# A change to a kernel

A Trainium2 kernel in Tile. Each change is traced through the code before it is run; then its result is given, and at the end why.

## The inputs

The reference program's inputs, by name, type and shape:

~~~text
x: float32 [32, 128, 128]
ctx_1024: float32 [32, 128, 128]
L0_attn_ddlerp_w: float32 [128, 128]
L0_attn_mix_r: float32 [128]
L0_attn_mix_k: float32 [128]
L0_attn_mix_v: float32 [128]
L0_attn_mix_g: float32 [128]
L0_attn_mix_w: float32 [128]
L0_attn_r_w: float32 [128, 128]
L0_attn_k_w: float32 [128, 128]
L0_attn_v_w: float32 [128, 128]
L0_attn_g_w: float32 [128, 128]
L0_attn_w_w: float32 [128, 128]
L0_attn_out_w: float32 [128, 128]
L0_attn_gn_weight: float32 [128]
L0_attn_gn_bias: float32 [128]
L0_xattn_wq_w: float32 [128, 1024]
L0_xattn_wq_b: float32 [1024]
L0_xattn_wk_w: float32 [128, 1024]
L0_xattn_wk_b: float32 [1024]
L0_xattn_wv_w: float32 [128, 1024]
L0_xattn_wv_b: float32 [1024]
L0_xattn_mk: float32 [1, 128, 1024]
L0_xattn_mv: float32 [1, 128, 1024]
L0_xattn_wo_w: float32 [1024, 128]
L0_xattn_wo_b: float32 [128]
L0_ffn_router_w: float32 [8, 128]
L0_ffn_w1: float32 [8, 512, 128]
L0_ffn_b1: float32 [8, 512]
L0_ffn_w2: float32 [8, 128, 512]
L0_ffn_b2: float32 [8, 128]
L1_attn_mask: int32 [2, 256]
L1_attn_Wq: float32 [128, 128]
L1_attn_Wk: float32 [128, 128]
L1_attn_Wv: float32 [128, 128]
L1_attn_gq: float32 [8]
L1_attn_bq: float32 [8]
L1_attn_gk: float32 [8]
L1_attn_bk: float32 [8]
L1_attn_Wo: float32 [128, 128]
L1_attn_bo: float32 [128]
L1_xattn_W_proj: float32 [128, 128]
L1_xattn_b_proj: float32 [128]
L1_ffn_weight: float32 [128, 128]
L1_ffn_bias: float32 [128]
L1_ffn_delta_w: float32 [128, 4]
L1_ffn_delta_act: float32 [1]
~~~

## The kernel

This version passes the check below. Parts that the changes do not touch are left out, as marked.

~~~python
import bisect
import heapq
import math
from contextlib import ExitStack
import numpy as np
import concourse.bass as bass
import concourse.tile as tile
from concourse import mybir
from concourse._compat import with_exitstack
from concourse.masks import make_identity
F32 = mybir.dt.float32
BF16 = mybir.dt.bfloat16
I32 = mybir.dt.int32
AF = mybir.ActivationFunctionType
ALU = mybir.AluOpType
AX = mybir.AxisListType
PSUM = bass.MemoryType.PSUM
P = 128
NB, T, D = 32, 128, 128
SIZES = (2, 2, 2, 4, 4, 4, 4, 4, 4, 2)
FIRST = tuple(sum(SIZES[:g]) for g in range(len(SIZES)))
NG = len(SIZES)
GB = max(SIZES)
assert sum(SIZES) == NB
H, DH = 16, 8
XH, XD = 16, 64
E, FF = 8, 512
NF = FF // P
# ... lines 29 to 31 left out
WINDOW = 64
COLS = {}
for _name, _n in (("mix_r", 1), ("mix_k", 1), ("mix_v", 1), ("mix_g", 1), ("mix_w", 1),
                  ("gn_w", 1), ("gn_b", 1), ("bq", 8), ("bk", 8),
                  ("bv", 8), ("gq", 1), ("lbq", 1), ("gk", 1), ("lbk", 1)):
    _at = sum(n for _, n in COLS.values())
# ... lines 38 to 50 stand in the diff
    def __init__(self, pool, tag, bufs, shape, name, dt=F32):
        self.pool, self.tag, self.bufs, self.shape, self.name, self.dt = pool, tag, bufs, shape, name, dt
        self.ap, self.left, self.held, self.follow = None, 0, False, []
    def __call__(self):
# ... lines 55 to 60 stand in the diff
    SWITCH, KEEP = 0.13, 0.0
    def __init__(self):
        self.ops, self.seen, self.at, self.size = [], {}, 0.0, 1.0
    def op(self, eng, weight, fn, r=(), w=(), land=0.0, at=None, mode=None):
        i = len(self.ops)
        deps, tiles = set(), []
        for keys, write in ((r, False), (w, True)):
            for key in keys:
                key, part = key if isinstance(key, tuple) and isinstance(key[0], (Ring, str)) else (key, None)
# ... lines 70 to 86 left out
        after = [[] for _ in range(n)]
# ... lines 88 to 97 left out
        turns, modes = {}, dict.fromkeys(engines)
# ... lines 99 to 108 left out
        given = dict.fromkeys(turns, 0)
# ... lines 110 to 177 left out
def decoder_kernel(ctx: ExitStack, tc: tile.TileContext, a: dict, out: bass.AP):
    nc = tc.nc
    vec, act, pool, pe, sync = nc.vector, nc.scalar, nc.gpsimd, nc.tensor, nc.sync
    const = ctx.enter_context(tc.tile_pool(name="const", bufs=1))
    ps_big = ctx.enter_context(tc.tile_pool(name="ps_big", bufs=2, space=PSUM))
    ps_one = ctx.enter_context(tc.tile_pool(name="ps_one", bufs=4, space=PSUM))
    loads = []
    layer0 = ExitStack()
    const0 = layer0.enter_context(tc.tile_pool(name="const0", bufs=1))
    def load(name, shape, src, at=0.0, pool=const):
        t = pool.tile(shape, F32, tag=name, name=name)
        loads.append((at, name, t, src))
        return t
    x = []
    xv = a["x"].rearrange("b t d -> t b d")
    ov = out.rearrange("b t d -> t b d")
    for g in range(NG):
        xg = const.tile([P, SIZES[g], D], F32, tag=f"x{g}", name=f"x{g}")
# ... lines 196 to 210 stand in the diff
    wproj = load("wproj", [P, 2, D], a["woT"].rearrange("(c p) n -> p c n", p=P), at=3)
    fw = load("fw", [P, D], a["fw"], at=3)
    fdw = load("fdw", [P, 4], a["fdw"], at=3)
    def col(name, i=0):
        at, n = COLS[name]
        assert i < n
        return cols[:, at + i : at + i + 1]
    def row(name):
        at, n = ROWS[name]
        return rows[:, at : at + n]
    ident = const.tile([P, P], F32, tag="ident", name="ident")
# ... lines 222 to 239 left out
    vec.scalar_tensor_tensor(out=cenp, in0=hmp.unsqueeze(1).to_broadcast([P, DH, H]),
                             scalar=-1.0 / DH, in1=ident.rearrange("p (d h) -> p d h", h=H),
                             op0=ALU.mult, op1=ALU.add)
    center = const.tile([P, H, DH], F32, tag="center", name="center")
    vec.scalar_tensor_tensor(out=center, in0=hm.unsqueeze(2).to_broadcast([P, H, DH]),
                             scalar=-1.0 / DH, in1=ident.rearrange("p (h d) -> p h d", d=DH),
                             op0=ALU.mult, op1=ALU.add)
# ... lines 247 to 259 left out
    pool.iota(rank, pattern=[[-1, E]], base=E, channel_multiplier=0,
              allow_small_or_imprecise_dtypes=True)
    ut = const.tile([P, P], BF16, tag="ut", name="ut")
    pool.memset(ut, 1.0)
    pool.affine_select(out=ut, in_=ut, pattern=[[1, P]], compare_op=ALU.is_ge, fill=0.0,
                       base=-1, channel_multiplier=-1)
    ones16 = const.tile([P, P], BF16, tag="ones16", name="ones16")
    pool.memset(ones16, 1.0)
# ... lines 268 to 281 stand in the diff
    vec.memset(half[:, 1:2], 0.5 * math.exp(-0.5))
    gn2 = const.tile([P, 2], F32, tag="gn2", name="gn2")
    vec.tensor_scalar_mul(gn2[:, 0:1], col("gn_w"), 0.5)
    vec.tensor_scalar_mul(gn2[:, 1:2], col("gn_b"), 0.5)
    bq8 = const.tile([P, 8], F32, tag="bq8", name="bq8")
# ... lines 287 to 291 left out
    plan = None
    def V(weight, fn, r=(), w=()):
        plan.op("DVE", weight, fn, r, w)
    def A(weight, fn, r=(), w=()):
        plan.op("ACT", weight, fn, r, w)
    def G(weight, fn, r=(), w=(), land=0.0):
        plan.op("POOL", weight, fn, r, w, land)
    def M(weight, fn, r=(), w=(), mode=None):
        plan.op("PE", weight, fn, r, w, mode=mode)
    def S(weight, fn, r=(), w=(), land=3.0):
        plan.op("SP", weight, fn, r, w, land)
    def big(name):
        return Ring(ps_big, "big", 2, [P, 2, 512], name)
    def one(shape, name):
        return Ring(ps_one, "one", 4, shape, name)
    def xk(g):
        return f"x{g}"
    small, work = None, None
    def sm(shape, tag, name, bufs=3, dt=F32):
        return Ring(small, tag, bufs, shape, name, dt)
    def wt(shape, tag, name, bufs=2, dt=F32):
        return Ring(work, tag, bufs, shape, name, dt)
    def statistics(g, tag):
        mv = sm([P, SIZES[g], 2], f"{tag}_mv", f"{tag}_mv{g}", 2)
        ve, rstd, off = (sm([P, SIZES[g]], f"{tag}_{n}", f"{tag}_{n}{g}", 2) for n in ("ve", "rstd", "off"))
# ... lines 317 to 322 left out
        size, plan.size = plan.size, 1.0
        for i in range(SIZES[g]):
            V(0.45, moments(i), [(xk(g), i)], [(mv, i)])
        plan.size = size
        V(0.3, lambda: vec.tensor_scalar_add(ve(), mv()[:, :, 1], LN_EPS), [mv], [ve])
        G(1.0, lambda: pool.tensor_tensor(rstd(), ve(), mhalf[:, 0:SIZES[g]], ALU.pow), [ve], [rstd])
        V(0.3, lambda: vec.scalar_tensor_tensor(out=off(), in0=mv()[:, :, 0], scalar=-1.0, in1=rstd(),
                                                op0=ALU.mult, op1=ALU.mult), [mv, rstd], [off])
# ... lines 331 to 341 stand in the diff
        def fn():
            for i in range(SIZES[g]):
                act.activation(xn()[:, i], x[g][:, i], AF.Identity, scale=rstd()[:, i : i + 1],
                               bias=off()[:, i : i + 1])
        A(1.95, fn, [xk(g), rstd, off], [xn])
# ... lines 347 to 361 left out
        for _ in range(3):
            E(4 * weight, step, [var], [y, t])
    def turn4(g, src, view, name):
        ps = one([P, SIZES[g], T], name)
# ... lines 366 to 370 left out
    def turned(g, src, view, name, tag, bufs=2):
        ps = turn4(g, src, view, f"{name}p")
        t = wt([P, SIZES[g], T], tag, name, bufs)
        A(0.6, lambda: act.copy(t(), ps()), [ps], [t])
        return t
# ... lines 376 to 379 left out
    def add_bias(g, name):
        G(1.27, lambda: pool.tensor_add(x[g], x[g], row(name).unsqueeze(1).to_broadcast([P, SIZES[g], D])),
          ["rows"], [xk(g)])
    def project(g, src, w, name, keys=()):
        y_ps = one([P, SIZES[g], D], name)
        def fn():
            for b in range(SIZES[g]):
# ... lines 387 to 393 stand in the diff
    def rwkv(g):
        start, n = plan.at, SIZES[g]
        early = g < 3
        def w(i):
            return rw[:, i, :]
        def ring(tag, name=None, bufs=1, shape=(P, SIZES[g], T)):
            return wt(list(shape), tag, f"{name or tag}{g}", bufs)
        xn = normal(g, "rw")
        xp = ring("xp", shape=(P, SIZES[g], T + 1))
        ps = turn4(g, xn, same, f"rw_xnp{g}")
# ... lines 404 to 415 left out
        dd = ring("dd")
# ... lines 417 to 421 left out
        dx, la, lb = ring("dx"), ring("la"), ring("lb")
# ... lines 423 to 483 left out
        plan.at = start + 0.2 + SIZES[g] / 5
# ... lines 485 to 497 left out
        rstd = sm([P, SIZES[g], H], "gn_rstd", f"gn_rstd{g}", 1)
# ... lines 499 to 509 left out
    def load_ctxT(g, tag):
        t = wt([P, SIZES[g], T], "ctxT", f"{tag}_ctxT{g}")
        S(0.5, lambda: sync.dma_start(out=t(), in_=a["ctxT"][:, FIRST[g] * T : (FIRST[g] + SIZES[g]) * T]
                                      .rearrange("p (b t) -> p b t", t=T)), [], [t])
        return t
    def value_bias():
# ... lines 516 to 524 stand in the diff
            for c in range(8):
                pe.matmul(ps(), rep()[:, c], wo[:, c], start=(c == 0), stop=(c == 7))
        M(2.05, fn, [rep, "wo"], [ps])
        V(0.3, lambda: vec.tensor_add(row("wo_b"), row("wo_b"), ps()), [ps], ["rows"])
    def xattn0(g):
        start, n = plan.at, SIZES[g]
        plan.at = start - 0.95
        cT = load_ctxT(g, "xa")
        plan.at = start - 1.5
        xn = normal(g, "xa")
        xnT = turned(g, xn, same, f"xa_xnT{g}", "xa_xnT", 1)
# ... lines 536 to 588 left out
        plan.at = start + n / 4
        y_ps = one([P, n, D], f"xy{g}")
# ... lines 591 to 593 left out
        size, plan.size = plan.size, 1.0
        for b in range(n):
            M(1.85, lambda b=b: out_proj(b), [*outs, "wo"], [(y_ps, b)])
        plan.size = size
        residual(g, y_ps)
    def slot(g, c, b0, q, k, sums):
        m = f"{g}_{c}_{b0}"
        sc = big(f"sc{m}")
# ... lines 602 to 610 left out
        nm = sm([P, 2, 2], "nm", f"nm{m}")
        V(1.22, lambda: vec.tensor_reduce(nm(), sc().rearrange("p j (b k) -> p j b k", k=2 * T), AX.X,
                                          ALU.max, negate=True), [sc], [nm])
        e = wt([P, 2, 2, 2, T], "e", f"e{m}", 3)
        eT = wt([P, 2, 2, 2, T], "eT", f"eT{m}", 3)
        for par in range(2):
            def exps(par=par):
                for b in range(2):
# ... lines 619 to 625 stand in the diff
                    for b in range(2):
                        pe.transpose(tr()[:, half, b], e()[:, par, b, half], ident)
            M(0.44, turn, [(e, par)], [tr])
            if par:
                A(0.6, lambda tr=tr: act.copy(eT()[:, 1], tr()), [tr], [(eT, 1)])
# ... lines 631 to 653 stand in the diff
                pe.matmul(lg_ps()[:, b], xnT()[:, b], rwt, start=True, stop=True)
        M(0.95, logits, [xnT, "rwt"], [lg_ps])
        def st(shape, tag, dt=F32):
            return sm(shape, tag, f"{tag}{g}", 2, dt)
# ... lines 658 to 671 stand in the diff
                                                op0=ALU.mult, op1=ALU.add), [hot1, lg], [rest])
        m2, hot2 = first_max(rest, 2)
# ... lines 674 to 703 stand in the diff
                plan.at = base + 0.1 * (2 * b + i)
                def scatter(b=b, i=i):
                    at = slots[:, i, b0 + b : b0 + b + 1]
                    pool.tensor_copy(at, place[:, i, b0 + b : b0 + b + 1])
# ... lines 708 to 829 stand in the diff
    NVX = 3
# ... lines 831 to 837 stand in the diff
                                                  start=True, stop=True), [t], [ps2])
            V(0.2, lambda w=w, ps2=ps2: vec.tensor_copy(w, ps2()), [ps2], ["wqkv"])
    vxs = []
    def pad_values():
# ... lines 842 to 849 left out
        xnT = turned(g, normal(g, "sa"), same, f"sa_xnT{g}", "xnT")
# ... lines 851 to 853 left out
        size, plan.size = plan.size, 1.0
# ... lines 855 to 860 left out
        plan.size = size
# ... lines 862 to 865 left out
        E, eng, size = (V, vec, 0.6) if g < LEAD else (G, pool, 1.0)
# ... lines 867 to 892 left out
        xnT = turned(g, normal(g, "wa"), same, f"wa_xnT{g}", "xnT")
        add_bias(g, "b_proj")
        return xnT, cT, hqs, vx, vkey, band
    def attention(m, b, qT, kT, headmask, vx, vkey, mask, o):
        n = plan.at
        plan.at = n - 1.2
        km = wt([P, 4, T], "km", f"km{m}")
# ... lines 900 to 916 left out
        for half in range(2):
            def sc(half=half):
                return scs[half]().rearrange("p j (h k) -> p (j h) k", k=T)
            plan.at = n - 1.2
            nm = sm([P, 8], "nm16", f"nm16_{m}_{half}")
            e = wt([P, 8, T], "e16", f"e16_{m}_{half}", 4)
            V(1.22, lambda nm=nm, sc=sc: vec.tensor_reduce(nm(), sc(), AX.X, ALU.max, negate=True),
# ... lines 924 to 930 stand in the diff
                tr = one([P, 4, T], f"tr16_{m}_{half}_{j}")
                def turn(j=j, tr=tr, e=e):
                    for i in range(4):
                        pe.transpose(tr()[:, i], e()[:, 4 * j + i], ident)
                M(0.44, turn, [e], [tr])
# ... lines 936 to 942 left out
        plan.at = n
# ... lines 944 to 949 left out
        M(0.44, turn_back, [avs], [ot])
        rs = sm([P, H], "rs16", f"rs16_{m}")
        def normalise():
            oh = ot().rearrange("p i (j c) -> p (i j) c", c=VP)
            vec.reciprocal(rs(), oh[:, :, DH])
# ... lines 955 to 963 stand in the diff
            vec.tensor_scalar_max(amax(), amax(), 1e-30)
            vec.tensor_single_scalar(amax().bitcast(I32), amax().bitcast(I32), 0x7F800000, ALU.bitwise_and)
            factor(scale(), amax())
            vec.reciprocal(inv(), scale())
        V(1.3 + 1.0 * w, scales, [src], [amax, scale, inv])
        def inverse():
            pool.tensor_mul(t(), view(src()), bc(inv(), 32))
            pool.tensor_scalar(t(), t(), 6.0, -6.0, ALU.min, ALU.max)
        G(3.6 * w, inverse, [src, inv], [t])
        def steps():
            vec.tensor_single_scalar(c().bitcast(I32), t().bitcast(I32), 0x7F800000, ALU.bitwise_and)
            vec.tensor_scalar(c(), c(), 1.0, 4.0, ALU.max, ALU.min)
        V(0.2 + 1.3 * w, steps, [t], [c])
        def rounds():
            vec.scalar_tensor_tensor(out=t(), in0=c(), scalar=RND, in1=t(), op0=ALU.mult, op1=ALU.add)
            vec.scalar_tensor_tensor(out=t(), in0=c(), scalar=-RND, in1=t(), op0=ALU.mult, op1=ALU.add)
        V(0.3 + 2.0 * w, rounds, [c], [t])
        G(2.5 * w, lambda: pool.tensor_mul(t(), t(), bc(scale(), 32)), [scale], [t])
        return t
    fwt = {}
    def ffn_weights():
        for name, src, n in (("fw_f", fdw, 4), ("fa_f", row("d_act"), 1)):
            f = fwt[name] = const.tile([P, n], F32, tag=name, name=name)
# ... lines 987 to 997 stand in the diff
        V(0.2, lambda: vec.tensor_copy(fwt["T"], ps()), [ps], ["fwqT"])
    def ffn(g):
        xn = normal(g, "ff")
        add_bias(g, "f_b")
# ... lines 1002 to 1008 left out
    plan = Plan()
    with tc.tile_pool(name="small0", bufs=1) as small, tc.tile_pool(name="work0", bufs=1) as work:
        for at, name, t, src in loads:
# ... lines 1012 to 1016 left out
        plan.at = -0.5
        value_bias()
        for g in range(NG):
            plan.at, plan.size = FIRST[g] / 4 - 1.7, SIZES[g] / 4
            rwkv(g)
            if g == 0:
                plan.at, plan.size = 0.3, 1.0
                clear()
            plan.at, plan.size = FIRST[g] / 4, SIZES[g] / 4
# ... lines 1026 to 1043 stand in the diff
            jobs += [("sa", g + 1)] * (g + 1 < NG) + [("wa", g)]
# ... lines 1045 to 1051 stand in the diff
            o = wt([P, SIZES[g], H, DH], "o16", f"{tag}_o{g}")
            plan.size = 1.0
            for b in range(SIZES[g]):
                plan.at = n
# ... lines 1056 to 1065 left out
def _layout(i):
# ... lines 1067 to 1069 left out
    rw = [f["L0_attn_ddlerp_w"].T] + [across(f[f"L0_attn_{n}_w"]).T for n in "kgw"]
    rw += [across(f["L0_attn_out_w"].T), f["L0_attn_r_w"].T, f["L0_attn_v_w"].T]
    c = {f"mix_{m}": f[f"L0_attn_mix_{m}"] for m in "rkvgw"}
    c |= {"gn_w": across(f["L0_attn_gn_weight"]), "gn_b": across(f["L0_attn_gn_bias"]),
# ... lines 1074 to 1080 stand in the diff
        "ctx": f["ctx_1024"],
        "ctxT": f["ctx_1024"].reshape(NB * T, D).T,
# ... lines 1083 to 1088 stand in the diff
        "mkT": f["L0_xattn_mk"][0].T,
        "mv": f["L0_xattn_mv"][0],
        "wo": f["L0_xattn_wo_w"],
        "routerT": f["L0_ffn_router_w"].T,
# ... lines 1093 to 1116 left out
~~~

## The check

Each version is built for the chip and then run in the instruction-level simulator with its race detector on. The run must end, and the outputs must be finite and agree with the reference within bounds. A version can fail by a data race, a semaphore race, a deadlock, NaN or inf, wrong values, a read of memory that it has not written, or a refusal by the build. The simulator fills memory that was never written with NaN and refuses most reads of bytes that still belong to an earlier tile. Tile gives a tile its slot at its first write; tiles of one tag take their slots in the order in which the code first writes them, while other ready work may be reordered; a deadlock over slots is found when the kernel is built.

## Change 1, to the kernel above

~~~diff
--- before.py
+++ after.py
@@ -38,13 +38,16 @@
     COLS[_name] = (_at, _n)
 NCOL = sum(n for _, n in COLS.values())
 ROWS = {}
-for _name, _n in (("bv", XH * XD), ("wo_b", D), ("bo", D), ("b_proj", D), ("f_b", D), ("d_act", 1)):
+for _name, _n in (("wo_b", D), ("bo", D), ("b_proj", D), ("f_b", D), ("d_act", 1)):
     _at = sum(n for _, n in ROWS.values())
     ROWS[_name] = (_at, _n)
 NROW = sum(n for _, n in ROWS.values())
 CAP = NB * T
 BLK = 2 * P
 NBLK = (2 * CAP + E * (BLK - 1)) // BLK
+BLK1 = (2 * FIRST[-1] * T - E * (BLK - 1)) // BLK
+LEVELS = CAP // BLK
+ROW = D + 4
 RW_DD, RW_K, RW_G, RW_W, RW_OUT, RW_R, RW_V = range(7)
 NRW = 7
 class Ring:
@@ -55,6 +58,8 @@
         if self.ap is None:
             self.ap = self.pool.tile(self.shape, self.dt, tag=self.tag, bufs=self.bufs, name=self.name)
         return self.ap
+class Given:
+    space = None
 class Plan:
     HANDOVER = {("PE", "ACT"): 0.2, ("PE", "DVE"): 0.2, ("DVE", "PE"): 0.13, ("DVE", "ACT"): 0.17,
                 ("DVE", "POOL"): 0.2, ("ACT", "DVE"): 0.07, ("ACT", "POOL"): 0.15, ("POOL", "DVE"): 0.05}
@@ -196,15 +201,15 @@
         x.append(xg)
     for g in range(NG):
         loads.append((FIRST[g] / 4 - 1.9, f"x{g}", x[g], xv[:, FIRST[g] : FIRST[g] + SIZES[g], :]))
-    rw = load("rw", [P, NRW, D], a["rw"], at=-1.89, pool=const0)
+    rw = load("rw", [P, NRW, D], a["rw"], at=-1.89)
     cols = const.tile([P, NCOL], F32, tag="cols", name="cols")
     sync.dma_start(out=cols, in_=a["cols"])
-    wk = load("wk", [P, XH * XD], a["wk"], at=-1.0, pool=const0)
-    wv = load("wv", [P, XH * XD], a["wv"], at=-0.97, pool=const0)
-    wq = load("wq", [P, XH * XD], a["wq"], at=-0.98, pool=const0)
+    wk = load("wk", [P, XH * XD], a["wk"], at=-1.0)
+    wv = load("wv", [P, XH * XD], a["wv"], at=-0.97)
+    wq = load("wq", [P, XH * XD], a["wq"], at=-0.98)
     rows = load("rows", [P, NROW], a["rows"].partition_broadcast(P), at=-0.96)
-    mkT = load("mkT", [P, 8, T], a["mkT"].rearrange("(c p) m -> p c m", p=P), at=-0.95, pool=const0)
-    mvx = load("mvx", [P, XH, XD], a["mv"].rearrange("p (h d) -> p h d", d=XD), at=-0.94, pool=const0)
+    mkT = load("mkT", [P, 8, T], a["mkT"].rearrange("(c p) m -> p c m", p=P), at=-0.95)
+    mvx = load("mvx", [P, XH, XD], a["mv"].rearrange("p (h d) -> p h d", d=XD), at=-0.94)
     wo = load("wo", [P, 8, D], a["wo"].rearrange("(c p) n -> p c n", p=P), at=-0.93, pool=const0)
     rwt = load("rwt", [P, E], a["routerT"], at=0.9, pool=const0)
     wqkv = load("wqkv", [P, 3 * D], a["wqkvT"], at=3)
@@ -268,14 +273,31 @@
     region = const.tile([P, 1, E], F32, tag="region", name="region")
     pool.iota(region, pattern=[[CAP, E]], base=0, channel_multiplier=0,
               allow_small_or_imprecise_dtypes=True)
-    blkno = const.tile([1, NBLK, 1], F32, tag="blkno", name="blkno")
-    pool.iota(blkno, pattern=[[1, NBLK]], base=0, channel_multiplier=0,
+    level = const0.tile([P, LEVELS + 1, E], F32, tag="level", name="level")
+    pool.iota(level, pattern=[[1, LEVELS + 1], [0, E]], base=-1, channel_multiplier=0,
+              allow_small_or_imprecise_dtypes=True)
+    expert = const0.tile([P, LEVELS + 1, E], F32, tag="expert", name="expert")
+    pool.iota(expert, pattern=[[0, LEVELS + 1], [1, E]], base=0, channel_multiplier=0,
+              allow_small_or_imprecise_dtypes=True)
+    begins = const0.tile([P, LEVELS + 1, E], F32, tag="begins", name="begins")
+    pool.iota(begins, pattern=[[BLK, LEVELS + 1], [CAP, E]], base=-BLK - E * CAP, channel_multiplier=0,
+              allow_small_or_imprecise_dtypes=True)
+    ones = const0.tile([P, (LEVELS + 1) * E], F32, tag="ones", name="ones")
+    pool.memset(ones, 1.0)
+    turn_no = const0.tile([P, 1], F32, tag="turn_no", name="turn_no")
+    pool.iota(turn_no, pattern=[[0, 1]], base=1, channel_multiplier=1,
+              allow_small_or_imprecise_dtypes=True)
+    token = const0.tile([P, NB], F32, tag="token", name="token")
+    pool.iota(token, pattern=[[T, NB]], base=1, channel_multiplier=1,
               allow_small_or_imprecise_dtypes=True)
     dram = ctx.enter_context(tc.tile_pool(name="dram", bufs=1, space=bass.MemoryType.DRAM))
-    xreg = dram.tile([E * CAP, D], F32, tag="xreg", name="xreg")
-    yblk = dram.tile([NBLK * BLK, D], F32, tag="yblk", name="yblk")
+    xreg = dram.tile([E * CAP + BLK, ROW], F32, tag="xreg", name="xreg")
+    ytok = dram.tile([1 + 2 * NB * T + NBLK * BLK, D], F32, tag="ytok", name="ytok")
+    nobody = const.tile([P, NBLK, 2], F32, tag="nobody", name="nobody")
+    pool.iota(nobody, pattern=[[BLK, NBLK], [P, 2]], base=1 + 2 * NB * T, channel_multiplier=1,
+              allow_small_or_imprecise_dtypes=True)
     spill = {n: dram.tile([P, GB * T], F32, tag=f"spill_{n}", name=f"spill_{n}") for n in "vr"}
-    zero = const0.tile([P, 512], F32, tag="zero", name="zero")
+    zero = const.tile([P, 4 * ROW], F32, tag="zero", name="zero")
     pool.memset(zero, 0.0)
     half = const.tile([P, 2], F32, tag="half", name="half")
     vec.memset(half[:, 0:1], 0.5)
@@ -331,11 +353,11 @@
         return rstd, off
     def normal(g, tag, bufs=1):
         rstd, off = statistics(g, tag)
-        xn = wt([P, SIZES[g], D], f"{tag}_xn", f"{tag}_xn{g}", bufs)
+        xn = wt([P, SIZES[g], ROW if tag == "moe" else D], f"{tag}_xn", f"{tag}_xn{g}", bufs)
         if tag in ("rw", "xa", "moe"):
             def scale():
                 for i in range(SIZES[g]):
-                    pool.tensor_scalar(xn()[:, i], x[g][:, i], rstd()[:, i : i + 1], off()[:, i : i + 1],
+                    pool.tensor_scalar(xn()[:, i, 0:D], x[g][:, i], rstd()[:, i : i + 1], off()[:, i : i + 1],
                                        ALU.mult, ALU.add)
             G(2.0, scale, [xk(g), rstd, off], [xn])
             return xn
@@ -387,7 +409,7 @@
                 pe.matmul(y_ps()[:, b], src()[:, b], w, start=True, stop=True)
         M(1.0, fn, [src, *keys], [y_ps])
         residual(g, y_ps)
-    sel = const0.tile([P, DH, DH, H], F32, tag="sel", name="sel")
+    sel = const.tile([P, DH, DH, H], F32, tag="sel", name="sel")
     for j in range(DH):
         pool.tensor_copy(sel[:, j], ident.rearrange("p (h j) -> p j h", j=DH)[:, j].unsqueeze(1)
                          .to_broadcast([P, DH, H]))
@@ -516,9 +538,10 @@
         ps = one([P, D], "bv_ps")
         bk = cols[:, COLS["bk"][0] : COLS["bk"][0] + 8]
         V(1.2, lambda: vec.tensor_sub(mkT, mkT, bc(bk, T)), [], ["mkT"])
-        rep = wt([P, 8, T], "e", "bv_rep", 3)
+        bvr, rep = wt([P, XH * XD], "e", "bv_row", 3), wt([P, 8, T], "e", "bv_rep", 3)
+        S(1.3, lambda: sync.dma_start(out=bvr(), in_=a["bvrow"].partition_broadcast(P)), [], [bvr], 2.2)
         V(1.2, lambda: vec.tensor_sub(mvx.rearrange("p h d -> p (h d)"), mvx.rearrange("p h d -> p (h d)"),
-                                      row("bv")), ["rows"], ["mvx"])
+                                      bvr()), [bvr], ["mvx"])
         at = COLS["bv"][0]
         G(2.0, lambda: pool.tensor_copy(rep(), bc(cols[:, at : at + 8], T)), [], [rep])
         def fn():
@@ -619,7 +642,7 @@
                     act.activation(e()[:, par, b], sc()[:, par, b * 2 * T : (b + 1) * 2 * T]
                                    .rearrange("p (c k) -> p c k", k=T), AF.Exp, bias=nm()[:, par, b : b + 1],
                                    accum_out=sums()[:, b0 + b, par : par + 1])
-            A(1.37, exps, [sc, nm], [(e, par), (sums, (par, b0))])
+            A(1.37, exps, [sc, nm], [(e, par), (sums, (par, b0)), ("exp", (m, par))])
             tr = one([P, 2, 2, T], f"tr{m}_{par}")
             def turn(par=par, tr=tr):
                 for half in range(2):
@@ -631,23 +654,28 @@
             else:
                 V(0.68, lambda tr=tr: vec.tensor_copy(eT()[:, 0], tr()), [tr], [(eT, 0)])
         return eT
-    wgt = const.tile([P, NB, 2], F32, tag="wgt", name="wgt")
     slots = const.tile([P, 2, NB], I32, tag="slots", name="slots")
     place = const.tile([P, 2, NB], F32, tag="place", name="place")
-    hots = const.tile([P, 2, NB, E], F32, tag="hots", name="hots")
+    code = const.tile([P, NBLK], F32, tag="code", name="code")
+    tab = const.tile([1, 2, NBLK], I32, tag="tab", name="tab")
     taken = const.tile([P, NB + 1, E], BF16, tag="taken", name="taken")
     pool.memset(taken[:, 0], 0.0)
     def clear():
         for e in range(E):
             S(5.0, lambda e=e: sync.dma_start(
                 out=xreg[e * CAP : (e + 1) * CAP, :].rearrange("(p r) d -> p (r d)", p=P)
-                .rearrange("p (a n) -> p a n", n=512),
-                in_=zero.unsqueeze(1).to_broadcast([P, CAP * D // P // 512, 512])), [("scan", (1 + e // 4, 2 * (e % 4)))], [("xzero", e)], 3.0)
+                .rearrange("p (a n) -> p a n", n=4 * ROW),
+                in_=zero.unsqueeze(1).to_broadcast([P, CAP // P // 4, 4 * ROW])),
+              [("scan", (1 + e // 4, 2 * (e % 4)))], [("xzero", e)], 3.0)
+        S(0.5, lambda: sync.dma_start(
+            out=xreg[E * CAP :, :].rearrange("(p r) d -> p (r d)", p=P), in_=zero[:, 0 : BLK // P * ROW]),
+          [("scan", (2, 7))], [("xzero", E)], 3.0)
     scattered = []
     def route(g):
         b0 = FIRST[g]
         xn = normal(g, "moe")
-        xnT = turned(g, xn, same, f"moe_xnT{g}", "moe_xnT", 1)
+        xnT = turned(g, xn, lambda t: t[:, :, 0:D], f"moe_xnT{g}", "moe_xnT", 1)
+        G(0.12, lambda: pool.tensor_copy(xn()[:, :, D + 3], token[:, b0 : b0 + SIZES[g]]), [], [(xn, 3)])
         lg_ps = one([P, SIZES[g], E], f"lg_ps{g}")
         def logits():
             for b in range(SIZES[g]):
@@ -658,14 +686,16 @@
         lg, rest = st([P, SIZES[g], E], "lg"), st([P, SIZES[g], E], "rest")
         V(0.2, lambda: vec.tensor_copy(lg(), lg_ps()), [lg_ps], [lg])
         def first_max(src, i):
-            m, km, hot = st([P, SIZES[g]], f"m{i}"), st([P, SIZES[g]], f"km{i}"), st([P, SIZES[g], E], f"hot{i}")
+            m, hot = st([P, SIZES[g]], f"m{i}"), st([P, SIZES[g], E], f"hot{i}")
+            def km():
+                return xn()[:, :, D + 2]
             def fn():
                 vec.tensor_reduce(m(), src(), AX.X, ALU.max)
                 vec.tensor_tensor(hot(), src(), bc(m(), E), ALU.is_equal)
                 vec.tensor_mul(hot(), hot(), rank.to_broadcast([P, SIZES[g], E]))
                 vec.tensor_reduce(km(), hot(), AX.X, ALU.max)
                 vec.tensor_tensor(hot(), hot(), bc(km(), E), ALU.is_equal)
-            V(0.9, fn, [src], [m, km, hot])
+            V(0.9, fn, [src], [m, (xn, 2), hot])
             return m, hot
         m1, hot1 = first_max(lg, 1)
         V(0.2, lambda: vec.scalar_tensor_tensor(out=rest(), in0=hot1(), scalar=-3e38, in1=lg(),
@@ -674,30 +704,28 @@
         th = st([P, SIZES[g]], "th")
         V(0.2, lambda: vec.tensor_sub(th(), m1(), m2()), [m1, m2], [th])
         A(0.25, lambda: act.activation(th(), th(), AF.Tanh, scale=0.5), [], [th])
-        wa, wb = wgt[:, b0 : b0 + SIZES[g], 0], wgt[:, b0 : b0 + SIZES[g], 1]
         def weights():
-            vec.tensor_scalar(wa, th(), 0.5, 0.5, ALU.mult, ALU.add)
-            vec.tensor_scalar(wb, th(), -0.5, 0.5, ALU.mult, ALU.add)
-        V(0.4, weights, [th], [("wgt", g)])
+            vec.tensor_scalar(xn()[:, :, D], th(), 0.5, 0.5, ALU.mult, ALU.add)
+            vec.tensor_scalar_mul(xn()[:, :, D + 1], th(), -1.0)
+        V(0.4, weights, [th], [(xn, 0)])
         both = st([P, SIZES[g], E], "both", BF16)
         def count():
             vec.tensor_add(both(), hot1(), hot2())
             for b in range(SIZES[g]):
                 vec.tensor_add(taken[:, b0 + b + 1], taken[:, b0 + b], both()[:, b])
-        V(0.8, count, [hot1, hot2], ["taken", both])
+        V(0.8, count, [hot1, hot2] + [f"taken{g - 1}"] * (g > 0), [f"taken{g}", both])
         pl_ps = one([P, SIZES[g], E], f"pl_ps{g}")
         def places():
             pe.matmul(pl_ps(), ut, both(), start=True, stop=False)
             pe.matmul(pl_ps(), ones16, taken[:, b0 : b0 + SIZES[g]], start=False, stop=True)
-        M(0.3, places, [both, "taken"], [pl_ps])
+        M(0.3, places, [both, f"taken{g}"], [pl_ps])
         pl = st([P, SIZES[g], E], "pl")
         V(0.2, lambda: vec.tensor_add(pl(), pl_ps(), region.to_broadcast([P, SIZES[g], E])), [pl_ps], [pl])
         for i, hot in enumerate((hot1, hot2)):
             def find(i=i, hot=hot):
-                vec.tensor_copy(hots[:, i, b0 : b0 + SIZES[g]], hot())
                 vec.tensor_mul(hot(), hot(), pl())
                 vec.tensor_reduce(place[:, i, b0 : b0 + SIZES[g]], hot(), AX.X, ALU.add)
-            V(0.6, find, [pl], [hot, ("hots", (g, i)), ("place", (g, i))])
+            V(0.4, find, [pl], [hot, ("place", (g, i))])
         base = plan.at
         for b in range(SIZES[g]):
             for i in range(2):
@@ -708,122 +736,188 @@
                     d = pool.indirect_dma_start(
                         out=xreg, out_offset=bass.IndirectOffsetOnAxis(ap=at, axis=0),
                         in_=xn()[:, b], in_offset=None)
-                    tc.declare_no_dep(d.ins, group="scatter", reason="rows of their own")
+                    for group in ("scatter", "fetches"):
+                        tc.declare_no_dep(d.ins, group=group, reason="rows of their own")
                     tc.add_to_no_dep_group("scatter", d.ins)
-                    scattered.append(d.ins)
+                    scattered.append((g, d.ins))
                 plan.size = 1.0
                 G(1.25, scatter, [xn, ("place", (g, i)), "xzero"], [("xreg", (g, b, i)), ("slots", (g, b, i))], 2.5)
-    def block_table():
-        n_ps = one([P, E], "n_ps")
-        M(0.2, lambda: pe.matmul(n_ps(), ones16, taken[:, NB], start=True, stop=True), ["taken"], [n_ps])
-        tab = const.tile([1, 2, NBLK], I32, tag="tab", name="tab")
+    def wait_for(d, instructions):
+        for i in instructions:
+            tc.add_manual_dep(d.ins, i.name, mybir.DependencyInfo(
+                mybir.DependencyClass.Sync, mybir.DependencyReason.DATA), reason="all its rows are there")
+    state = {}
+    def block_table(second):
+        n = FIRST[-1] if not second else NB
+        line = [P, LEVELS + 1, E]
+        key = f"tab{int(second)}"
+        n_ps = one([P, E], f"{key}_n")
+        M(0.2, lambda: pe.matmul(n_ps(), ones16, taken[:, n], start=True, stop=True), [f"taken{NG - 1 if second else NG - 2}"], [n_ps])
         def st(shape, tag, dt=F32):
-            return const.tile(shape, dt, tag=tag, name=tag)
-        end = st([P, 1, E + 1], "end")
-        def blocks():
-            nb_i = st([P, E], "nb_i", I32)
-            vec.tensor_scalar_add(nb_i, n_ps(), BLK - 1.0)
-            vec.tensor_single_scalar(nb_i, nb_i, BLK.bit_length() - 1, ALU.arith_shift_right)
-            vec.memset(end[:, :, 0:1], 0.0)
-            vec.tensor_copy(end[:, 0, 1:], nb_i)
-            for e in range(1, E):
-                vec.tensor_add(end[:, :, e + 1 : e + 2], end[:, :, e + 1 : e + 2], end[:, :, e : e + 1])
-            ends = end[0:1, :, 1:].to_broadcast([1, NBLK, E])
-            past = st([1, NBLK, E], "past")
-            vec.tensor_tensor(past, blkno.to_broadcast([1, NBLK, E]), ends, ALU.is_ge)
-            ex = st([1, NBLK], "ex")
-            vec.tensor_reduce(ex, past, AX.X, ALU.add)
-            vec.tensor_scalar_min(ex, ex, E - 1.0)
-            vec.tensor_mul(past, past, ends)
-            first = st([1, NBLK], "first")
-            vec.tensor_reduce(first, past, AX.X, ALU.max)
-            vec.tensor_sub(first, blkno[:, :, 0], first)
-            vec.tensor_scalar_mul(first, first, float(BLK))
-            vec.scalar_tensor_tensor(out=first, in0=ex, scalar=float(CAP), in1=first, op0=ALU.mult, op1=ALU.add)
-            vec.tensor_scalar_mul(ex, ex, float(P))
-            vec.tensor_copy(tab[:, 0], first)
-            vec.tensor_copy(tab[:, 1], ex)
-        V(4.5, blocks, [n_ps], ["tab", "end"])
-        def results():
-            move = st([P, 1, E], "move")
-            vec.tensor_scalar_mul(move, end[:, :, 0:E], float(BLK))
-            vec.tensor_sub(move, move, region)
-            hv = hots.rearrange("p i b e -> p (i b) e")
-            vec.tensor_mul(hv, hv, move.to_broadcast([P, 2 * NB, E]))
-            by = st([P, 2 * NB], "by")
-            vec.tensor_reduce(by, hv, AX.X, ALU.add)
-            vec.tensor_add(by, by, place.rearrange("p i b -> p (i b)"))
-            vec.tensor_copy(slots.rearrange("p i b -> p (i b)"), by)
-        V(2.5, results, ["end", "hots", "place"], ["slots", "hots"])
-        return tab
-    def expert_block(j, tab):
+            return const0.tile(shape, dt, tag=f"{key}_{tag}", name=f"{key}_{tag}")
+        def blocks_of(name, more):
+            t, f = st([P, E], f"{name}i", I32), st([P, 1, E], name)
+            vec.tensor_scalar_add(t, n_ps(), more)
+            vec.tensor_single_scalar(t, t, BLK.bit_length() - 1, ALU.arith_shift_right)
+            vec.tensor_copy(f[:, 0], t)
+            return f
+        valid, count, hit = (sm(line, f"tab_{t}", f"{key}_{t}", 1) for t in ("valid", "count", "hit"))
+        col = st([P, 3], "col")
+        def find():
+            lv = level[:, 1:]
+            if not second:
+                state["full"] = full = blocks_of("full", 0.0)
+                state["taken"] = st([P, LEVELS, E], "taken")
+                vec.memset(valid()[:, 0:1], 0.0)
+                vec.tensor_tensor(valid()[:, 1:], lv, full.to_broadcast([P, LEVELS, E]), ALU.is_lt)
+            else:
+                full, some = state["full"], blocks_of("some", BLK - 1.0)
+                v, w = valid()[:, 1:], hit()[:, 1:]
+                vec.tensor_tensor(valid()[:, 0:1], some, full, ALU.is_gt)
+                vec.tensor_tensor(v, lv, some.to_broadcast([P, LEVELS, E]), ALU.is_lt)
+                vec.tensor_sub(v, v, state["taken"])
+                vec.tensor_tensor(w, lv, full.to_broadcast([P, LEVELS, E]), ALU.is_equal)
+                vec.tensor_mul(w, w, valid()[:, 0:1].to_broadcast([P, LEVELS, E]))
+                vec.tensor_sub(v, v, w)
+                vec.scalar_tensor_tensor(out=begins[:, 0:1], in0=full, scalar=float(BLK), in1=begins[:, 1:2],
+                                         op0=ALU.mult, op1=ALU.add)
+            vec.tensor_tensor_scan(count().rearrange("p k e -> p (k e)"), ones,
+                                   valid().rearrange("p k e -> p (k e)"), 0.0, ALU.mult, ALU.add)
+            if not second:
+                vec.scalar_tensor_tensor(out=state["taken"], in0=count()[:, 1:], scalar=float(BLK1), in1=valid()[:, 1:],
+                                         op0=ALU.is_le, op1=ALU.mult)
+            vec.scalar_tensor_tensor(out=hit(), in0=count(), scalar=turn_no[:, 0:1], in1=valid(),
+                                     op0=ALU.is_equal, op1=ALU.mult)
+            for i, of in enumerate((begins, expert)):
+                vec.tensor_mul(count(), hit(), of)
+                vec.tensor_reduce(col[:, i : i + 1], count(), AX.XY, ALU.add)
+            vec.tensor_scalar_add(col[:, 0:1], col[:, 0:1], float(E * CAP))
+            vec.tensor_scalar(col[:, 2:3], col[:, 1:2], -1.0, float(E), ALU.mult, ALU.add)
+            vec.tensor_scalar_mul(col[:, 1:2], col[:, 1:2], float(P))
+        V(5.5, find, [n_ps, f"{key}_first"], [valid, count, hit, f"{key}_col"])
+        wide = wt([P, 3, P], "raw", f"{key}_wide", 2)
+        V(0.6, lambda: [vec.tensor_scalar_mul(wide()[:, i], ident, col[:, i : i + 1]) for i in range(3)],
+          [f"{key}_col"], [wide])
+        ps = one([P, 3, P], f"{key}_ps")
+        M(0.7, lambda: pe.matmul(ps().rearrange("p i n -> p (i n)"), ones[:, 0:P], wide().rearrange("p i n -> p (i n)"),
+                                 start=True, stop=True), [wide], [ps])
+        j0, m = (BLK1, NBLK - BLK1) if second else (0, BLK1)
+        def keep():
+            vec.tensor_copy(tab[:, :, j0 : j0 + m], ps()[0:1, 0:2, 0:m])
+            vec.tensor_copy(code[:, j0 : j0 + m], ps()[:, 2, 0:m])
+        V(0.5, keep, [ps], [key])
+    given = Given()
+    def turns(tag, tiles, j):
+        r = Ring(given, tag, len(tiles), None, f"{tag}{j}")
+        r.ap = tiles[j % len(tiles)]
+        return r
+    def parts(t, n, width):
+        return [t[:, i * 2 * width : (i + 1) * 2 * width].rearrange("p (c d) -> p c d", d=width) for i in range(n)]
+    w_tiles = [wk, wq, wv, mkT.rearrange("p c m -> p (c m)"), mvx.rearrange("p h d -> p (h d)")]
+    w_keys = ["wk", "wq", "wv", "mkT", "mvx"]
+    b_tiles = [const.tile([P, NF + D], F32, tag=f"wb{i}", name=f"wb{i}") for i in range(5)]
+    xr_tiles = parts(sel.rearrange("p j k h -> p (j k h)"), 3, ROW) + parts(zero, 2, ROW)
+    yr_tiles = parts(rw.rearrange("p i n -> p (i n)"), 3, D)
+    results = []
+    BLK_AT = [0.04]
+    def expert_block(j, first):
         def wished(blocks):
-            plan.at = (j + blocks) / NBLK - 3
-        wished(-3)
-        wts = wt([P, 2 * FF + NF + D], "wts", f"wts{j}", 6)
-        xr = wt([P, 2, D], "xr", f"xr{j}", 6)
-        def fetch():
-            row0 = sync.value_load(tab[0:1, 0, j : j + 1], min_val=0, max_val=E * CAP - BLK)
-            wrow = sync.value_load(tab[0:1, 1, j : j + 1], min_val=0, max_val=(E - 1) * P)
-            sync.dma_start(out=wts(), in_=a["wexp"][bass.ds(wrow, P), :])
-            d = sync.dma_start(out=xr(), in_=xreg[bass.ds(row0, BLK), :].rearrange("(c p) d -> p c d", p=P))
-            if j == 0:
-                for s in scattered:
-                    tc.add_manual_dep(d.ins, s.name, mybir.DependencyInfo(
-                        mybir.DependencyClass.Sync, mybir.DependencyReason.DATA), reason="all rows are there")
-        S(1.2, fetch, ["tab", "xreg"], [wts, xr], 4.0)
+            plan.at = first + (j + blocks) * BLK_AT[0]
+        wished(-4)
+        w, wb, xr = turns("wts", w_tiles, j), turns("wb", b_tiles, j), turns("xr", xr_tiles, j)
+        key = f"tab{int(j >= BLK1)}"
+        def fetch_weights():
+            row = sync.value_load(tab[0:1, 1, j : j + 1], min_val=0, max_val=(E - 1) * P)
+            sync.dma_start(out=w(), in_=a["wexp"][bass.ds(row, P), 0 : 2 * FF])
+            sync.dma_start(out=wb(), in_=a["wexp"][bass.ds(row, P), 2 * FF :])
+        S(1.2, fetch_weights, [key], [w, wb] + w_keys[j : j + 1], 4.0)
+        def fetch_rows():
+            row = sync.value_load(tab[0:1, 0, j : j + 1], min_val=0, max_val=E * CAP)
+            d = sync.dma_start(out=xr(), in_=xreg[bass.ds(row, BLK), :].rearrange("(c p) d -> p c d", p=P))
+            there = [i for g, i in scattered if g < NG - 1 or j >= BLK1]
+            if j < BLK1:
+                tc.declare_no_dep(d.ins, group="scatter", keep=there, reason="rows of other blocks")
+                tc.add_to_no_dep_group("fetches", d.ins)
+            if j in (0, BLK1):
+                wait_for(d, there)
+        S(1.0, fetch_rows, [key] + [("xreg", (g, b, i)) for g in range(NG - 1 if j < BLK1 else NG)
+                                    for b in range(SIZES[g]) for i in range(2)], [xr], 3.5)
+        wished(-0.6)
         tr = one([P, 2, P], f"xr_ps{j}")
         def turn():
             for c in range(2):
-                pe.transpose(tr()[:, c], xr()[:, c], ident)
-        wished(-0.6)
+                pe.transpose(tr()[:, c], xr()[:, c, 0:D], ident)
         M(0.24, turn, [xr], [tr])
-        xT = wt([P, 2, P], "xT", f"xT{j}")
+        xT = tiles_of("xT", j, [P, 2, P])
         V(0.42, lambda: vec.tensor_copy(xT(), tr()), [tr], [xT])
-        hT = wt([P, NF, BLK], "eT16", f"hT{j}", 4)
+        which, spare, to, wgt, at = (sm([P, 2], f"bk_{n}", f"bk_{n}{j}", 3, dt) for n, dt in
+                                          (("which", F32), ("none", F32), ("to", F32), ("wgt", F32), ("at", I32)))
+        def whose():
+            vec.tensor_scalar(which(), xr()[:, :, D + 2], code[:, j : j + 1], None, ALU.is_equal)
+            vec.scalar_tensor_tensor(out=to(), in0=which(), scalar=float(NB * T), in1=xr()[:, :, D + 3],
+                                     op0=ALU.mult, op1=ALU.add)
+            vec.scalar_tensor_tensor(out=spare(), in0=to(), scalar=0.0, in1=nobody[:, j],
+                                     op0=ALU.is_equal, op1=ALU.mult)
+            vec.tensor_add(to(), to(), spare())
+            vec.tensor_mul(wgt(), which(), xr()[:, :, D + 1])
+            vec.tensor_add(wgt(), wgt(), xr()[:, :, D])
+        V(1.0, whose, [xr, key], [which, spare, to, wgt])
+        hT = tiles_of("hT", j, [P, NF, BLK])
         h_ps = big(f"h_ps{j}")
         def hid(f):
             return h_ps()[:, f % 2, f // 2 * BLK : (f // 2 + 1) * BLK]
         y_ps = one([P, 2, D], f"moe_y{j}")
         for f in range(NF):
             wished((0.0, 0.1, 0.5, 0.6)[f])
-            M(0.44, lambda f=f: pe.matmul(hid(f), wts()[:, f * P : (f + 1) * P],
+            M(0.44, lambda f=f: pe.matmul(hid(f), w()[:, f * P : (f + 1) * P],
                                          xT().rearrange("p c t -> p (c t)"), start=True, stop=True),
-              [wts, xT], [(h_ps, f % 2)])
-            A(0.47, lambda f=f: act.activation(hT()[:, f], hid(f), AF.Gelu,
-                                               bias=wts()[:, 2 * FF + f : 2 * FF + f + 1]),
-              [(h_ps, f % 2), wts], [(hT, f)])
+              [w, xT], [(h_ps, f % 2)])
+            A(0.47, lambda f=f: act.activation(hT()[:, f], hid(f), AF.Gelu, bias=wb()[:, f : f + 1]),
+              [(h_ps, f % 2), wb] + ["exp"] * (j < BLK1), [(hT, f), ("gelu", (j, f))])
         for c in range(2):
             def second(c=c):
                 for f in range(NF):
                     pe.matmul(y_ps()[:, c], hT()[:, f, c * P : (c + 1) * P],
-                              wts()[:, FF + f * P : FF + (f + 1) * P], start=(f == 0), stop=(f == NF - 1))
+                              w()[:, FF + f * P : FF + (f + 1) * P], start=(f == 0), stop=(f == NF - 1))
             wished(1.3 + 0.5 * c)
-            M(0.93, second, [hT, wts], [(y_ps, c)])
-        yr = wt([P, 2, D], "yr", f"yr{j}", 4)
-        V(0.42, lambda: vec.tensor_add(yr(), y_ps(), wts()[:, 2 * FF + NF :].unsqueeze(1).to_broadcast([P, 2, D])),
-          [y_ps, wts], [yr])
-        S(0.5, lambda: sync.dma_start(out=yblk[j * BLK : (j + 1) * BLK, :].rearrange("(c p) d -> p c d", p=P),
-                                      in_=yr()), [yr], [("yblk", j)])
+            M(0.93, second, [hT, w], [(y_ps, c)])
+        yr = turns("yr", yr_tiles, j)
+        def result():
+            vec.tensor_add(yr(), y_ps(), wb()[:, NF:].unsqueeze(1).to_broadcast([P, 2, D]))
+            for c in range(2):
+                vec.tensor_scalar_mul(yr()[:, c], yr()[:, c], wgt()[:, c : c + 1])
+        V(0.9, result, [y_ps, wb, wgt], [yr] + ["rw"] * (j < 3))
+        for c in range(2):
+            def scatter(c=c):
+                pool.tensor_copy(at()[:, c : c + 1], to()[:, c : c + 1])
+                d = pool.indirect_dma_start(
+                    out=ytok, out_offset=bass.IndirectOffsetOnAxis(ap=at()[:, c : c + 1], axis=0),
+                    in_=yr()[:, c], in_offset=None)
+                for group in ("results", "loads"):
+                    tc.declare_no_dep(d.ins, group=group, reason="places of their own")
+                tc.add_to_no_dep_group("results", d.ins)
+                results.append((j, d.ins))
+            G(1.25, scatter, [yr, to], [("ytok", (j, c)), (at, c)], 2.5)
     def combine(g):
-        plan.size = 1.0
-        for b in range(SIZES[g]):
+        blocks = BLK1 + E if FIRST[g] + SIZES[g] <= 4 else NBLK
+        plan.size = SIZES[g] / 4
+        y2 = wt([P, 2, SIZES[g], D], "y2", f"y2_{g}", 2)
+        def fetch():
+            need = [i for j, i in results if j < blocks]
             for i in range(2):
-                at = FIRST[g] + b
-                yg = wt([P, D], "yg", f"yg{at}_{i}", 8)
-                G(1.0, lambda i=i, at=at, yg=yg: pool.indirect_dma_start(
-                    out=yg(), out_offset=None, in_=yblk,
-                    in_offset=bass.IndirectOffsetOnAxis(ap=slots[:, i, at : at + 1], axis=0)),
-                  ["slots", "yblk"], [yg], 2.5)
-                if g < LEAD:
-                    V(0.36, lambda i=i, at=at, yg=yg, b=b: vec.scalar_tensor_tensor(
-                        out=x[g][:, b], in0=yg(), scalar=wgt[:, at, i : i + 1], in1=x[g][:, b],
-                        op0=ALU.mult, op1=ALU.add), [yg], [(xk(g), b)])
-                    continue
-                def weigh(i=i, at=at, yg=yg, b=b):
-                    pool.tensor_scalar(yg(), yg(), wgt[:, at, i : i + 1], None, ALU.mult)
-                    pool.tensor_add(x[g][:, b], x[g][:, b], yg())
-                G(0.6, weigh, [], [yg, (xk(g), b)])
+                row = 1 + i * NB * T + FIRST[g] * T
+                d = sync.dma_start(out=y2()[:, i], in_=ytok[row : row + SIZES[g] * T, :]
+                                   .rearrange("(b t) d -> t b d", t=T))
+                if blocks < NBLK:
+                    tc.declare_no_dep(d.ins, group="results", keep=need, reason="other tokens' places")
+                    tc.add_to_no_dep_group("loads", d.ins)
+                wait_for(d, need)
+        S(0.8, fetch, [("ytok", (j, c)) for j in range(BLK1, blocks) for c in range(2)], [y2], 3.0)
+        for i in range(2):
+            if g < LEAD:
+                V(0.69, lambda i=i: vec.tensor_add(x[g], x[g], y2()[:, i]), [y2], [xk(g)])
+            else:
+                G(1.3, lambda i=i: pool.tensor_add(x[g], x[g], y2()[:, i]), [y2], [xk(g)])
     LEAD = 2
     RG = 4
     VP = 32
@@ -831,7 +925,7 @@
     def centre_qk():
         for i in range(2):
             w = wqkv[:, i * D : (i + 1) * D]
-            ps, t, ps2 = one([P, P], f"wc_t{i}"), wt([P, P], "wc", f"wc{i}"), one([P, P], f"wc_m{i}")
+            ps, t, ps2 = one([P, P], f"wc_t{i}"), wt([P, P], "la", f"wc{i}", 1), one([P, P], f"wc_m{i}")
             M(0.2, lambda w=w, ps=ps: pe.transpose(ps(), w, ident), ["wqkv"], [ps])
             V(0.2, lambda ps=ps, t=t: vec.tensor_copy(t(), ps()), [ps], [t])
             M(0.3, lambda t=t, ps2=ps2: pe.matmul(ps2(), t(), center.rearrange("p h d -> p (h d)"),
@@ -924,7 +1018,7 @@
               [scs[half]], [nm])
             V(1.22, lambda nm=nm, sc=sc, e=e: vec.tensor_add(e(), sc(), bc(nm(), T)), [scs[half], nm], [e])
             plan.at = n - 0.5
-            A(1.06, lambda e=e: act.activation(e(), e(), AF.Exp), [], [e])
+            A(1.06, lambda e=e: act.activation(e(), e(), AF.Exp), ["gelu"], [e])
             eT = wt([P, 8, T], "eT16", f"eT16_{m}_{half}", 4)
             eTs.append(eT)
             for j in range(2):
@@ -955,9 +1049,9 @@
             vec.tensor_mul(o()[:, b], oh[:, :, 0:DH], bc(rs(), DH))
         V(0.55, normalise, [ot], [rs, (o, b)])
     RND = 0.5 * 1.5 * 2.0**23
-    def quantise(src, view, nblk, factor, tag, n):
+    def quantise(src, view, nblk, factor, tag, n, tags=None):
         amax, scale, inv = (sm([P, nblk], f"{tag}_{k}", f"{tag}_{k}{n}", 2) for k in ("amax", "scale", "inv"))
-        t, c = (wt([P, nblk, 32], f"{tag}_{k}", f"{tag}_{k}{n}", 1) for k in "tc")
+        t, c = (wt([P, nblk, 32], tags[k] if tags else f"{tag}_{k}", f"{tag}_{k}{n}", 1) for k in "tc")
         w = nblk / 32
         def scales():
             vec.tensor_reduce(amax(), view(src()), AX.X, ALU.max, apply_absolute_value=True)
@@ -987,11 +1081,12 @@
             def factor(f=f, src=src):
                 act.activation(f, src, AF.Tanh, scale=4.0)
                 act.activation(f, f, AF.Exp, scale=0.5 * math.log(2.0))
-            A(0.6, factor, [], [name])
+            A(0.6, factor, ["rows", "fdw"], [name, ("exp", name)])
             V(0.2, lambda f=f: vec.tensor_scalar_mul(f, f, 0.25), [], [name])
-        src = wt([P, 4, 32], "fw_src", "fw_src", 1)
-        V(0.2, lambda: vec.tensor_copy(src().rearrange("p n k -> p (n k)"), fw), ["fw_f"], [src])
-        w_q = quantise(src, same, 4, lambda o, i: vec.tensor_mul(o, i, fwt["fw_f"]), "fwq", "")
+        src = wt([P, 4, 32], "dx", "fw_src", 1)
+        V(0.2, lambda: vec.tensor_copy(src().rearrange("p n k -> p (n k)"), fw), ["fw_f", "fw"], [src])
+        w_q = quantise(src, same, 4, lambda o, i: vec.tensor_mul(o, i, fwt["fw_f"]), "fwq", "",
+                       {"t": "lb", "c": "dd"})
         ps = one([P, P], "fwq_ps")
         M(0.2, lambda: pe.transpose(ps(), w_q().rearrange("p n k -> p (n k)"), ident), [w_q], [ps])
         fwt["T"] = const.tile([P, P], F32, tag="fwqT", name="fwqT")
@@ -1026,18 +1121,28 @@
             xattn0(g)
             plan.at, plan.size = (FIRST[g] + SIZES[g]) / 4 + 0.1, SIZES[g] / 4
             route(g)
-        plan.at, plan.size = NB / 4 + 0.2, 1.0
-        tab = block_table()
+        plan.at, plan.size = FIRST[-1] / 4 + 0.1, 1.0
+        centre_qk()
+        ffn_weights()
+        plan.at = FIRST[-1] / 4 + 0.25
+        block_table(False)
+        plan.at = NB / 4 + 0.2
+        block_table(True)
+        def tiles_of(name, j, shape):
+            return wt(shape, ("la", "lb")[j % 2], f"xT{j}", 1) if name == "xT" else wt(shape, "eT", f"hT{j}", 3)
+        for j in range(BLK1):
+            expert_block(j, NB / 4 + 0.15)
         with tc.manual_schedule(engines=engines):
             plan.run()
     layer0.close()
     plan = Plan()
     with tc.tile_pool(name="small1", bufs=1) as small, tc.tile_pool(name="work1", bufs=1) as work:
-        for j in range(NBLK):
-            expert_block(j, tab)
-        plan.at = -1
-        ffn_weights()
-        centre_qk()
+        def tiles_of(name, j, shape):
+            return wt(shape, "xT", f"xT{j}") if name == "xT" else wt(shape, "eT16", f"hT{j}", 4)
+        BLK_AT[0] = 0.5
+        for j in range(BLK1, NBLK):
+            expert_block(j, -NBLK * BLK_AT[0] - 8)
+        plan.at = -12
         pad_values()
         jobs = [("sa", 0)]
         for g in range(NG):
@@ -1045,7 +1150,7 @@
         n = 0
         for i, (tag, g) in enumerate(jobs):
             if tag == "sa":
-                plan.at = n - 8
+                plan.at = n - 12 if g < LEAD else n - 8
                 combine(g)
             plan.at, plan.size = n - 4, SIZES[g] / 4
             got = (prepare_sa if tag == "sa" else prepare_wa)(g, i)
@@ -1074,7 +1179,7 @@
           "bq": f["L0_xattn_wq_b"], "bk": f["L0_xattn_wk_b"],
           "bv": f["L0_xattn_wv_b"], "gq": np.tile(f["L1_attn_gq"], H), "lbq": np.tile(f["L1_attn_bq"], H),
           "gk": np.tile(f["L1_attn_gk"], H), "lbk": np.tile(f["L1_attn_bk"], H)}
-    r = {"bv": f["L0_xattn_wv_b"], "wo_b": f["L0_xattn_wo_b"], "bo": f["L1_attn_bo"],
+    r = {"wo_b": f["L0_xattn_wo_b"], "bo": f["L1_attn_bo"],
          "b_proj": f["L1_xattn_b_proj"], "f_b": f["L1_ffn_bias"], "d_act": f["L1_ffn_delta_act"]}
     got = {
         "x": f["x"],
@@ -1083,6 +1188,7 @@
         "rw": np.stack(rw, axis=1),
         "cols": np.concatenate([c[n].reshape(-1, P).T for n in COLS], axis=1),
         "rows": np.concatenate([r[n].reshape(-1) for n in ROWS]),
+        "bvrow": f["L0_xattn_wv_b"],
         "wq": f["L0_xattn_wq_w"],
         "wk": f["L0_xattn_wk_w"],
         "wv": f["L0_xattn_wv_w"],
~~~

### Trace

1. Hunks in order:
   - ROWS loses `bv`; new `BLK1`, `LEVELS`, `ROW`; new class `Given`.
   - `rw`, `wk`, `wv`, `wq`, `mkT`, `mvx`, `zero` and `sel` move from `const0` to `const`.
   - New iotas `level`, `expert`, `begins`, `turn_no`, `token`, `nobody`; `xreg` rows become ROW wide plus BLK rows; `ytok` replaces `yblk`.
   - `normal` widens the moe tile; `value_bias` loads `bvrow`; "exp" and "gelu" keys appear.
   - `route` packs weight, rank and token into the row; `taken` gets one key per group.
   - `block_table` is rewritten in two calls; `expert_block` reuses old weight tiles, weighs and scatters; `combine` loads linearly.
   - 22 blocks, `centre_qk` and `ffn_weights` move into the first plan, under borrowed tags.

2. Constants. NBLK = (8192 + 2040)//256 = 39. BLK1 = (2·30·128 − 2040)//256 = 5640//256 = 22. After 30 batches the sum of floor(n_e/256) is at least 5640/256, so at least 22 full blocks exist. At the end the sum of ceilings is at most 39, leaving at most 17 for `NBLK - BLK1`. Both counts fit for any routing.

3. Is the first table right? `level[:, 1:]` is 0..15; `valid` is level < full, with slot 0 zeroed. The scan gives a running count; `hit` on partition p is the entry whose count is p+1. `begins` at k, e is 256(k−1) + 4096e − 32768, and adding `float(E * CAP)` gives the region row. The matmul with `ones[:, 0:P]` against `ident` scaled by `col` puts col[n] in column n of every partition; `keep` takes columns 0..21. `ps` is 384 fp32, 1536 bytes, inside one bank. Correct.

4. Second table: `v` is (lv < some) − taken − the straddling level, and slot 0 is set where some > full, with its `begins` rewritten to 256·full + 4096e − 32768. Where some > full the subtracted level is below some and was not taken, so `v` stays 0 or 1. Can the second `find` be emitted before `state["full"]` exists? No key names it, but `tab_valid`, `tab_count` and `tab_hit` have one buffer each, so the second call's tiles follow the first's. How `Plan` enforces that is left out.

5. Padding blocks: no hit, so row 32768, expert 0, code 8. `xreg` has 32768 + 256 rows, and the last DMA of `clear` zeroes 128 × 264 elements, exactly 256 × 132. The others write 8 × 528 = 4224 per partition = 32 × 132. `max_val=E * CAP` permits the row. No unwritten byte is read.

6. Row contents. Columns 0..127 come from `scale`, 128 and 129 from `weights`, 130 from `km`, 131 from `token`, so all 132 are written. `km` is written twice, first and second choice, through the same part `(xn, 2)`; the second value remains, and the scatter reads whole `xn`. In `whose`, `code` = 8 − e equals rank 8 − e of the second choice, so `which` is 1 there. `to` is 1 + 128b + p, plus 4096 if second. The weight is 0.5 + 0.5th or 0.5 − 0.5th. Agrees with the removed `wa`, `wb`.

7. Duplicate destinations? The Trainium skill, on DMA, says a repeated index in one scatter keeps only one writer. Empty rows have to = 0 and take `nobody`, at most 8193 + 38·256 + 255 = 18176, while `ytok` has 1 + 8192 + 9984 = 18177 rows. Each token has one place per choice, so no index repeats and none leaves the tensor.

8. Do fetches of blocks 0..21 race with scatters of group 9? `declare_no_dep` drops that order but keeps `there`, the scatters with g < 9, all emitted because the op reads their "xreg" keys. The rows read lie in levels full after 30 batches; group 9 writes positions at or past n_e, hence other rows. Blocks from 22 on drop nothing and wait for all. Disjoint bytes close the omission.

9. Early `combine`: groups 0 and 1 have FIRST + SIZES ≤ 4 and use 30 blocks. Their tokens lie in levels 0 and 1. Full ones number at most 16 and come first in the level-major scan, so they are within the 22; a non-full one is the straddling level, at most 8, placed first in the second table, blocks 22..29. `need` holds those scatters, with "ytok" keys for 22..29. Later scatters write other places. Groups from 2 wait for 39 blocks.

10. Borrowed tiles. `w_tiles` are five of 1024 floats = 2·FF. `rw` has 896 ≥ 3·256, `sel` 1024 ≥ 3·264, `zero` 528 = 2·264. The first writers name `w_keys[j]` and "rw". `sel` and `zero` get no key. For `zero`, the fetch depends on scatters that read whole "xzero", hence on `clear`. For `sel`, could block 0's fetch be emitted before the last reader of `sel`? The readers are in left-out lines. `rwkv(9)` is wished at 30/4 − 1.7 = 5.8, while the fetch needs tab0, wished at 7.75, and is itself at about 7.99. The wish order favours safety; no printed key names `sel`.

11. Borrowed tags: `hT` in "eT" is 4·256 = 1024 elements, the size of `eT`; `xT` 256 fits "la"/"lb" of 512; `fw_src`, t and c are 128 elements. `bvr` and `rep` are 1024 in "e". All are created after the tag's earlier users, or at the start for "e". PSUM tags keep their slot sizes, and GpSimd touches no PSUM tile in the new operations. No slot cycle shows.

12. Keys across plans: `gelu` of the first 22 blocks reads "exp", written by earlier-added ops, including `factor`; attention reads "gelu" added before it. No cycle. `places` reads `taken{g}`, which chains through `taken{g-1}`; `taken[:, 30]` belongs to key taken8. `level`, `ones`, `token` and `state` live in `const0` and are used only before `layer0.close()`; `code`, `tab`, `nobody`, `zero` and `sel` are in `const`.

13. Space: the second plan loses `wts` 27744, `xr` 6144, `yr` 4096 and `yg` 4096 bytes, and gains about 30 KiB of kept tiles plus `y2` of 8192. The first gains about 2.6 KiB for `wb` and a few KiB of tables, and loses 4 KiB of `bv`. The total cannot be formed.

14. Weighing: no certain fault was found. The riskiest new access is the unordered `xreg` fetch beside group 9's scatters, closed by `keep=there` and the full-block condition. Remaining doubts are the unkeyed `sel` tile and the unseen `Plan` ring order. The forecast is a pass.

Verdict before the run: it passes the check (chance of passing: 69 in 100).

### Result

The version passed the check.

## Why change 1 passed

A near version produced NaN or inf:

~~~text
NonfiniteError: ytok_154 has 1152 nan elements, 1.7578125%
~~~

From that version to this one:

~~~diff
--- before.py
+++ after.py
@@ -802,8 +802,8 @@
         M(0.7, lambda: pe.matmul(ps().rearrange("p i n -> p (i n)"), ones[:, 0:P], wide().rearrange("p i n -> p (i n)"),
                                  start=True, stop=True), [wide], [ps])
-        j0, n = (BLK1, NBLK - BLK1) if second else (0, BLK1)
+        j0, m = (BLK1, NBLK - BLK1) if second else (0, BLK1)
         def keep():
-            vec.tensor_copy(tab[:, :, j0 : j0 + n], ps()[0:1, 0:2, 0:n])
-            vec.tensor_copy(code[:, j0 : j0 + n], ps()[:, 2, 0:n])
+            vec.tensor_copy(tab[:, :, j0 : j0 + m], ps()[0:1, 0:2, 0:m])
+            vec.tensor_copy(code[:, j0 : j0 + m], ps()[:, 2, 0:m])
         V(0.5, keep, [ps], [key])
     given = Given()
~~~

The most fragile place is the count behind both tables. `block_table` sets `n = FIRST[-1] if not second else NB` (30 or 32), and the lambda for `n_ps` reads `taken[:, n]` only when `plan.run()` calls it, so it sees the last value of `n` in that call. The passing code names the block number `m`, leaving `n` at 30 and 32. The rule is Python's late binding, from the code; no skill page bears on it.

In the near version, `j0, n = ...` rebinds `n` to 22 and 17. The first table then counts 22 batches, where only 15 full blocks are certain (5632 − 2040 = 3592, over 256), and the second counts 17 batches of 32. `some` may fall below `full`, so `valid` can go negative. Rows of real tokens get no block, and their places in `ytok` are never scattered to.

The message fits: 1152 elements at 1.7578125% is 65536 in all, the 512 × 128 load of a size-4 group, with 9 rows' worth of NaN. Likely the reader is `combine`'s `sync.dma_start` from `ytok`; the message does not name it.

With counts of 30 and 32, blocks 0 to 21 are full, at most 17 remain, and every place is written.

On a chip. No chip run of this version is shown, and a pass in the simulator leaves that open.

The trace in hindsight. Steps 2 to 9 decided it: block counts, table contents, destinations and early fetches all recount. Step 12 uses `taken[:, 30]` without testing that `n` still holds 30 when the lambda runs, which is the point the near version breaks; its key, `taken8`, is right. Step 4 rests on `Plan`'s left-out ring order, step 10 on unseen readers of `sel`, and step 13 forms no total. The pass settles that the build found space and that both orders held in this run; it does not settle them for another schedule.

To carry over. When a function queues lambdas that run later, check every local they read for a second assignment further down, and recompute table counts with the last value; a table short of blocks leaves result rows unwritten.
